# Two transformer layers with attention, low-rank feed-forward and routed experts

A Trainium2 kernel in Tile, and a series of changes to it. Each change is traced through the code, then its result is given.

The first loop walks 16 units of eight score blocks, running causal softmax attention while queued `feed_forward` steps and projections are slotted between blocks. TensorE writes PSUM banks that `dealt` shares out by tag, and ScalarE or VectorE copies them out to SBUF. Steps left over when that loop ends go into `sides` and run inside the second layer's loop over 128 items, where `weigh` exponentiates distance scores, `gather` sums over eight items and `settle` normalises. The last part routes tokens to experts through DRAM rows and combines the results. Tile adds the semaphores and gives each tag's slots out in the order of first writes.

## The inputs

The reference program's inputs, by name, type and shape:

~~~text
L0_attn_x: float32 [2, 1024, 128]
L0_attn_Wq: float32 [16, 64, 128]
L0_attn_bq: float32 [16, 64]
L0_attn_Wk: float32 [16, 64, 128]
L0_attn_bk: float32 [16, 64]
L0_attn_Wv: float32 [16, 64, 128]
L0_attn_bv: float32 [16, 64]
L0_attn_proj: float32 [1024, 128]
L0_ffn_W: float32 [128, 128]
L0_ffn_Wp: float32 [32, 128]
L0_ffn_bp: float32 [32]
L0_ffn_sim: float32 [32, 4]
L0_ffn_temp: float32 [1]
L0_ffn_Wd0: float32 [1, 128]
L0_ffn_Wu0: float32 [128, 1]
L0_ffn_Wd1: float32 [2, 128]
L0_ffn_Wu1: float32 [128, 2]
L0_ffn_Wd2: float32 [4, 128]
L0_ffn_Wu2: float32 [128, 4]
L0_ffn_Wd3: float32 [8, 128]
L0_ffn_Wu3: float32 [128, 8]
L1_attn_W_k: float32 [128, 128]
L1_attn_W_v: float32 [128, 128]
L1_attn_W_o: float32 [128, 128]
L1_ffn_Wr1: float32 [128, 32]
L1_ffn_br1: float32 [32]
L1_ffn_Wr2: float32 [32, 8]
L1_ffn_br2: float32 [8]
L1_ffn_Ws1: float32 [128, 512]
L1_ffn_bs1: float32 [512]
L1_ffn_Ws2: float32 [512, 128]
L1_ffn_bs2: float32 [128]
L1_ffn_We1: float32 [8, 128, 512]
L1_ffn_be1: float32 [8, 512]
L1_ffn_We2: float32 [8, 512, 128]
L1_ffn_be2: float32 [8, 128]
~~~

## The kernel

This version passes the check below. Parts that the changes do not touch are left out, as marked.

~~~python
import math
from contextlib import ExitStack, contextmanager
import concourse.bass as bass
import concourse.tile as tile
from concourse import mybir
from concourse.masks import make_identity
from concourse._compat import with_exitstack
FP = mybir.dt.float32
AF = mybir.ActivationFunctionType
ALU = mybir.AluOpType
AX = mybir.AxisListType
P = 128
EPS = 1e-5
NEG = -1e30
@with_exitstack
def two_layers(ctx: ExitStack, tc: tile.TileContext, a: dict, out: bass.AP):
    nc = tc.nc
    V, S, G, T = nc.vector, nc.scalar, nc.gpsimd, nc.tensor
    B, SEQ, D = a["L0_attn_x"].shape
    H, DH, _ = a["L0_attn_Wq"].shape
    NC = H * DH // P
    NB = SEQ // P
    NT = B * NB
    TOK = B * SEQ
    NG = TOK // 512
    ranks = [a[f"L0_ffn_Wd{i}"].shape[0] for i in range(4)]
    roff = [sum(ranks[:i]) for i in range(4)]
    NR = sum(ranks)
    NP = a["L0_ffn_Wp"].shape[0]
    H1, DK = 16, 8
    NE, _, I = a["L1_ffn_We1"].shape
    NF = I // P
    NH = a["L1_ffn_Wr1"].shape[1]
    const = ctx.enter_context(tc.tile_pool(name="const", bufs=1))
    xnp = ctx.enter_context(tc.tile_pool(name="xnp", bufs=2))
    work = ctx.enter_context(tc.tile_pool(name="work", bufs=3))
    small = ctx.enter_context(tc.tile_pool(name="small", bufs=4))
    banks = {}
    @contextmanager
    def dealt(waits="pool", **tags):
        assert sum(n * size for n, size in tags.values()) == 8
        with tc.tile_pool(name="ps", bufs=1, space=bass.MemoryType.PSUM, reuse_waits=waits) as pool:
            banks.update(pool=pool, tags=tags)
            yield
    def bank(tag):
        n, size = banks["tags"][tag]
        return banks["pool"].tile([P, size, 512], FP, tag=tag, name=f"{tag}p", bufs=n)
    def big():
        return bank("big")
    def tr():
        return bank("tr").rearrange("p o (j q) -> p (o j) q", q=P)
    def acc():
        return bank("acc").rearrange("p o (j q) -> p (o j) q", q=P)
    def mm(o, lhsT, rhs, start=True, stop=True):
        T.matmul(o, lhsT=lhsT, rhs=rhs, start=start, stop=stop)
    def bcast(ap, axis, shape):
        return ap.unsqueeze(axis).to_broadcast(list(shape))
    x = const.tile([P, NT, D], FP, name="x")
# ... lines 59 to 62 left out
    ident = const.tile([P, P], FP, name="ident")
    make_identity(nc, ident)
    NS = (2 * SEQ + NE * (P - 1)) // P
    dram = ctx.enter_context(tc.tile_pool(name="dram", bufs=1, space=bass.MemoryType.DRAM))
    rows = [dram.tile([SEQ, D], FP, name=f"rows{b}") for b in range(B)]
    given = [dram.tile([NS * P, D], FP, name=f"given{b}") for b in range(B)]
    def rsqrt_parts(y, v, least, op):
        c = small.tile(list(v.shape), FP, tag="rsq", name="rsq")
        def bound():
            V.tensor_scalar(c, v, least, None, op)
        def guess():
            S.activation(y, c, AF.Ln)
            S.activation(y, y, AF.Exp, scale=-0.5)
        def refine():
            V.tensor_tensor(c, c, y, ALU.mult)
            V.tensor_tensor(c, c, y, ALU.mult)
            V.tensor_scalar(c, c, -0.5, 1.5, ALU.mult, ALU.add)
            V.tensor_tensor(y, y, c, ALU.mult)
        return bound, guess, refine
    def rsqrt(*of):
        for part in rsqrt_parts(*of):
            part()
    def layernorm_T():
        xnT = xnp.tile([P, TOK], FP, tag="xnT", name="xnT")
        for g in range(NG):
            mv = small.tile([P, 4, 2], FP, tag="mv", name="mv")
            for j in range(4):
                st = small.tile([P, V.BN_STATS_DIM], FP, tag="st", name="st")
                V.bn_stats(st, x[:, 4 * g + j, :])
                V.bn_aggr(mv[:, j, :], st)
            rstd = small.tile([P, 4], FP, tag="rstd", name="rstd")
            rsqrt(rstd, mv[:, :, 1], EPS, ALU.add)
            t = tr()
            for j in range(4):
                xn = work.tile([P, D], FP, tag="xn", name="xn")
# ... lines 98 to 104 left out
    def transposed(dst, src):
        n, m = src.shape
        t = tr()
        T.transpose(t[:m, 0, :n], src, ident[:n, :n])
        V.tensor_copy(dst, t[:m, 0, :n])
    wkT = const.tile([P, D], FP, name="wkT")
    m2 = const.tile([P, D], FP, name="m2")
    iota = const.tile([P, 1, NE], FP, name="iota")
    for e in range(NE):
        G.memset(iota[:, :, e : e + 1], float(NE - e))
    wr1 = const.tile([P, NH], FP, name="wr1")
    br1 = const.tile([NH, 1], FP, name="br1")
    wr2 = const.tile([NH, NE], FP, name="wr2")
    br2 = const.tile([P, 1, NE], FP, name="br2")
    be1 = const.tile([P, (NE + 1) * NF], FP, name="be1")
    be2 = const.tile([NE + 1, D], FP, name="be2")
    NQ = H1 // 4
    pre = ExitStack()
    pp0 = pre.enter_context(tc.tile_pool(name="pre", bufs=1, side="right"))
    left = [pp0.tile([P, NB, H1, 32], FP, name="left0")]
    right = [pp0.tile([P, 4, H1, 32], FP, name="right0")]
    lT, rT = [[pp0.tile([P, SEQ], FP, name="lT00")]], [[pp0.tile([P, SEQ], FP, name="rT00")]]
    flat = lambda side, part: side.rearrange("p n h k -> p (n h) k")[:, :, part]
    def fill(side, eng, one):
        eng.memset(flat(side, slice(DK, 32)), 0.0)
        eng.memset(flat(side, slice(one, one + 1)), 1.0)
    def prepare(b, c, one, copies, scratch):
        n = b * NB + 4 * c
        L, R = left[b][:, 4 * c : 4 * c + 4], right[c]
        w = {}
        def sides():
            qp = one()
            for j in range(4):
                mm(qp[:, j, :], xn2T[:, bass.ts(n + j, P)], wkT)
            q3 = qp.rearrange("p j (h k) -> p (j h) k", k=DK)
            copies[0](flat(L, slice(0, DK)), q3)
            (S.mul if copies[1] is S.copy else V.tensor_scalar_mul)(flat(R, slice(0, DK)), q3, 2.0)
            w["sq"] = scratch()
            G.tensor_tensor(w["sq"], flat(L, slice(0, DK)), flat(L, slice(0, DK)), ALU.mult)
        def squares():
            nsq = small.tile([P, 4 * H1], FP, tag="nsq", name="nsq", bufs=1)
            V.tensor_reduce(nsq, w["sq"], AX.X, ALU.add, negate=True)
            V.tensor_copy(flat(L, slice(DK + 1, DK + 2)), nsq.unsqueeze(2))
            copies[1](flat(R, slice(DK, DK + 1)), nsq.unsqueeze(2))
        def turn(g, k, one=one):
            src, dst = ((L, lT[b][g]), (R, rT[b][g]))[k]
            t = one()
            for j in range(4):
                T.transpose(t[:, j, :], src[:, j, 4 * g : 4 * g + 4, :].rearrange("p h k -> p (h k)"), ident)
            copies[k](dst[:, c * 512 : (c + 1) * 512], t.rearrange("p j q -> p (j q)"))
        return sides, squares, lambda *of: lambda: turn(*of)
    mid = ctx.enter_context(ExitStack())
    side = mid.enter_context(tc.tile_pool(name="side", bufs=1))
    W = NR + 4 + NP
    wall = side.tile([P, D + W], FP, name="wall")
    brow = side.tile([P, 1, W], FP, name="brow")
    wu = side.tile([P, 2, D], FP, name="wu")
    G.memset(wu, 0.0)
    downs = [side.tile([P, P], FP, name=f"down{i}") for i in range(2)]
    for d in downs:
        G.memset(d, 0.0)
    spare = [acc]
    with ExitStack() as l0:
        wp = l0.enter_context(tc.tile_pool(name="l0w", bufs=1))
        wqkvT = wp.tile([P, 3, H * DH], FP, name="wqkvT")
        RH = SEQ // H
        M2 = H // 2
        assert 2 * DH == P and 2 * RH == P and NC == NB and NB == 8
        proj = wp.tile([P, M2, D], FP, name="proj")
        bz = wp.tile([P, H], FP, name="bz")
        bqk = wp.tile([P, 2 * NC], FP, name="bqk")
        mask = wp.tile([P, SEQ], FP, name="mask")
# ... lines 177 to 183 left out
        qkv = l0.enter_context(tc.tile_pool(name="qkv", bufs=3))
        zp = l0.enter_context(tc.tile_pool(name="zp", bufs=3))
        early = l0.enter_context(ExitStack())
        early.enter_context(dealt(big=(2, 2), tr=(2, 1), acc=(2, 1)))
        stage = early.enter_context(tc.tile_pool(name="stage", bufs=1))
        nat = []
        for i, k in enumerate("qkv"):
            w = stage.tile([P, NC, D], FP, name=f"nat_{k}")
# ... lines 192 to 196 left out
        bnat = stage.tile([2 * NC, P], FP, name="bnat")
# ... lines 198 to 202 left out
        vnat = stage.tile([H, 2, DH], FP, name="vnat")
# ... lines 204 to 211 left out
        for k, src in names.items():
            raw[k] = stage.tile(list(src.shape), FP, name=f"raw_{k}")
            nc.gpsimd.dma_start(raw[k], src)
        raw["wd"] = stage.tile([NR, D], FP, name="raw_wd")
        raw["wu"] = stage.tile([P, P], FP, name="raw_wu")
# ... lines 217 to 224 left out
        simI = stage.tile([NP, 4 + NP], FP, name="simI")
        nc.gpsimd.dma_start(simI[:, :4], a["L0_ffn_sim"])
        bp = stage.tile([NP, 1], FP, name="bp")
        nc.gpsimd.dma_start(bp, a["L0_ffn_bp"].unsqueeze(1))
        temp = stage.tile([P, 1], FP, name="temp")
# ... lines 230 to 234 left out
        raw["be1"] = stage.tile([(NE + 1) * NF, P], FP, name="raw_be1")
# ... lines 236 to 240 left out
        xn2T = xnp.tile([P, TOK], FP, tag="xnT", name="xn2T")
# ... lines 242 to 248 left out
        def small_weights():
# ... lines 250 to 260 left out
            sq = stage.tile([NP, 4], FP, name="simsq")
            V.tensor_tensor(sq, sim, sim, ALU.mult)
            ones = stage.tile([NP, P], FP, name="ones")
# ... lines 264 to 266 left out
            colscale = stage.tile([P, 4], FP, name="colscale")
# ... lines 268 to 281 left out
            wvT = stage.tile([P, D], FP, name="wvT")
            woT = stage.tile([P, D], FP, name="woT")
            transposed(wvT, raw["wv"])
            transposed(woT, raw["wo"])
            bd = stage.tile([P, D], FP, name="bd")
            t = tr()
            mm(t[:, 0, :], wvT, wkT)
            V.tensor_scalar(bd, t[:, 0, :], 1.0 / math.sqrt(DK), None, ALU.mult)
            bd3 = bd.rearrange("p (h k) -> p h k", k=DK)
            G.affine_select(
                out=bd3, in_=bd3, compare_op=ALU.is_ge, fill=0.0, base=0,
                pattern=[[-DK, H1], [0, DK]], channel_multiplier=1,
            )
            G.affine_select(
                out=bd3, in_=bd3, compare_op=ALU.is_ge, fill=0.0, base=DK - 1,
                pattern=[[DK, H1], [0, DK]], channel_multiplier=-1,
            )
            t = tr()
            mm(t[:, 0, :], bd, woT)
            V.tensor_copy(m2, t[:, 0, :])
        SC = 1.0 / math.sqrt(DH)
        def project(unit):
            b, c = divmod(unit["n"], NC)
            q = unit["q"] = qkv.tile([P, NB, 2, DH], FP, tag="q", name="q")
            k = unit["k"] = qkv.tile([P, SEQ], FP, tag="k", name="k")
            v = unit["v"] = qkv.tile([P, NB, P], FP, tag="v", name="v", bufs=4)
            cols = bass.ts(c, P)
            def heads(which, xs):
                t = acc().rearrange("p j q -> p (j q)")
                for hh in range(2):
                    hs = slice(hh * DH, (hh + 1) * DH)
                    mm(t[hs, :], wqkvT[:, which, c * P + hh * DH : c * P + (hh + 1) * DH], xs)
                return t
            def do_q(j, xs):
                t = heads(0, xs)
                S.activation(
                    q[:, 4 * j : 4 * j + 4].rearrange("p i r u -> p i u r"),
                    t.rearrange("p (i u r) -> p i u r", r=2, u=DH),
                    AF.Identity, bias=bqk[:, c : c + 1], scale=-SC,
                )
            def do_k(j, xs):
                t = heads(1, xs)
                V.tensor_scalar(k[:, bass.ts(j, 512)], t, bqk[:, NC + c : NC + c + 1], None, ALU.add)
            def do_v(j, xs):
                t = acc()
                for i in range(4):
                    for half in range(2):
                        hs = slice(half * DH, (half + 1) * DH)
                        mm(t[hs, i, :], xs[:, i * P + half * DH : i * P + (half + 1) * DH], wqkvT[:, 2, cols])
                S.copy(v[:, 4 * j : 4 * j + 4, :], t)
            out = []
            for f in (do_q, do_k, do_v):
                for j in range(SEQ // 512):
                    xs = xnT[:, b * SEQ + j * 512 : b * SEQ + (j + 1) * 512]
                    out.append(lambda f=f, j=j, xs=xs: f(j, xs))
            return out
        def scores(it):
            i, unit = it["i"], it["unit"]
            n = (i + 1) * P
            it["sc"] = [bank("sc").rearrange("p c q -> p (c q)")[:, :n] for hh in range(2)]
            for o in range(0, n, 512):
                w = min(512, n - o)
                for hh in range(2):
                    hs = slice(hh * DH, (hh + 1) * DH)
# ... lines 346 to 349 left out
        def weigh(it):
            n = (it["i"] + 1) * P
            it["sum"] = small.tile([P, 2], FP, tag="sums", name="sums")
            it["p"] = []
            for hh in range(2):
                nmax = small.tile([P, 1], FP, tag="nmax", name="nmax")
                p = pp.tile([P, SEQ], FP, tag=f"p{hh}", name=f"p{hh}")
                V.tensor_tensor_reduce(
                    out=p[:, :n], in0=it["sc"][hh], in1=mask[:, SEQ - n :],
                    scale=1.0, scalar=-NEG, op0=ALU.add, op1=ALU.min, accum_out=nmax,
                )
                S.activation(
                    p[:, :n], p[:, :n], AF.Exp, bias=nmax, scale=-1.0,
                    accum_out=it["sum"][:, hh : hh + 1],
                )
                it["p"].append(p)
        def divide(it):
            n = (it["i"] + 1) * P
            r = small.tile([P, 2], FP, tag="rz", name="rz")
            V.reciprocal(r, it["sum"])
            for hh in range(2):
                p = it["p"][hh]
                G.tensor_scalar(p[:, :n], p[:, :n], r[:, hh : hh + 1], SC, ALU.mult, ALU.mult)
        def flip(it, *heads):
            i, g = it["i"], it["i"] // 2
            group = it["group"]
            for hh in heads:
                if i % 2 == 0:
                    group["pT", hh] = tp.tile(
# ... lines 379 to 387 left out
        def keep(it, hh):
            i = it["i"]
            copy = (V.tensor_copy, S.copy)[hh]
            copy(
                it["group"]["pT", hh][:, : i + 1, i % 2].rearrange("p j r u -> p r j u"), it["t", hh]
            )
        def attend(group):
            g, unit = group["g"], group["unit"]
            v = unit["v"]
            z = zs[:, 256 * (g // 2) : 256 * (g // 2) + 256]
            def head(hh):
                for j in range(2 * g + 2):
                    i0 = max(0, j - 2 * g)
                    for r in range(2):
                        mm(
                            z[r * DH : (r + 1) * DH, hh * P + i0 * DH : (hh + 1) * P],
                            v[:, j, hh * DH : (hh + 1) * DH],
                            group["pT", hh][:, j, i0:, r, :],
                            start=j == 0, stop=j == 2 * g + 1,
                        )
            def leave():
                zT, c = unit["zT"], unit["n"] % NC
                V.tensor_tensor(
                    zT[:, :, :, 16 * g : 16 * g + 16].rearrange("p m h q -> p h q m"),
                    z.rearrange("p (h q m) -> p h q m", h=2, m=M2),
                    bz[:, 2 * c : 2 * c + 2].unsqueeze(2).unsqueeze(3).to_broadcast([P, 2, 16, M2]), ALU.add,
                )
                if g == 3:
                    ends.append(unit)
            if g < 2:
                return [lambda: (head(0), head(1), leave())]
            return [lambda: head(0), lambda: (head(1), leave())]
# ... lines 420 to 429 left out
        def measure(pair, j):
            st = small.tile([P, V.BN_STATS_DIM], FP, tag="st", name="st")
            V.bn_stats(st, x[:, pair["n0"] + j, :])
            V.bn_aggr(pair["mv"][:, j, :], st)
        def normed(pair, both):
            n0 = pair["n0"]
            def first():
                pair["mv"] = small.tile([P, 2, 2], FP, tag="mv2", name="mv2")
                measure(pair, 0)
            def start():
                measure(pair, 1)
                pair["rstd"] = small.tile([P, 2], FP, tag="rstd2", name="rstd2")
                pair["parts"] = rsqrt_parts(pair["rstd"], pair["mv"][:, :, 1], EPS, ALU.add)
                pair["parts"][0]()
            def guess():
                pair["parts"][1]()
            def end():
                pair["parts"][2]()
                xn = pair["xn"] = side.tile([P, 2, D], FP, tag="xn2", name="xn2", bufs=2)
                for j in range(2):
                    G.tensor_scalar(
                        xn[:, j, :], x[:, n0 + j, :], pair["mv"][:, j, 0:1], pair["rstd"][:, j : j + 1],
                        ALU.subtract, ALU.mult,
                    )
            return ([first] if both else []) + [start, guess, end]
        def turned(xs, dst):
            t = spare[0]()
            for j in range(xs.shape[1]):
                for half in range(2):
                    hs = slice(half * DH, (half + 1) * DH)
                    mm(t[hs, j, :], xs[:, j, hs], ident)
            S.copy(dst, t[:, : xs.shape[1], :].rearrange("p j q -> p (j q)"))
        def tokens(lhsT, rhs, n, tag):
# ... lines 463 to 467 left out
            o = side.tile([P, 2, n], FP, tag=tag, name=tag)
# ... lines 469 to 471 left out
        def feed_forward(n0):
            pair = {"n0": n0}
            pair["mv"] = small.tile([P, 2, 2], FP, tag="mv2", name="mv2")
            x2 = x[:, n0 : n0 + 2, :]
            def turn():
                xT = pair["xT"] = side.tile([P, 2 * P], FP, tag="xT", name="xT")
                turned(pair["xn"], xT)
            def project():
                pair["o"] = tokens(lambda j: pair["xT"][:, bass.ts(j, P)], lambda j: wall, D + W, "o")
            def split():
                o = pair["o"]
                G.tensor_tensor(x2, x2, o[:, :, :D], ALU.add)
                r = pair["r"] = side.tile([P, 2, W], FP, tag="r", name="r")
                G.tensor_tensor(r, o[:, :, D:], brow.to_broadcast([P, 2, W]), ALU.add)
                p2 = pair["p2"] = side.tile([P, 2, NP], FP, tag="p2", name="p2")
                G.tensor_tensor(p2, r[:, :, NR + 4 :], r[:, :, NR + 4 :], ALU.mult)
            def rank():
                red = pair["red"] = small.tile([P, 2], FP, tag="red2", name="red2")
                V.tensor_reduce(red, pair["p2"], AX.X, ALU.add)
                pair["norm"] = small.tile([P, 2], FP, tag="norm2", name="norm2")
                pair["parts"] = rsqrt_parts(pair["norm"], red, 1e-24, ALU.max)
                pair["parts"][0]()
            def guess_norm():
                pair["parts"][1]()
            def scale():
                pair["parts"][2]()
                lg = pair["lg"] = small.tile(s2, FP, tag="lg2", name="lg2")
                V.tensor_tensor(lg, pair["r"][:, :, NR : NR + 4], bcast(pair["norm"], 2, s2), ALU.mult)
            def order():
                lg = pair["lg"]
                top = small.tile([P, 2], FP, tag="top2", name="top2")
                hot = pair["hot"] = small.tile(s2, FP, tag="hot2", name="hot2")
                V.tensor_reduce(top, lg, AX.X, ALU.max)
                V.tensor_tensor(hot, lg, bcast(top, 2, s2), ALU.is_equal)
                V.tensor_tensor(lg, lg, bcast(top, 2, s2), ALU.subtract)
            def soften():
                S.activation(pair["lg"], pair["lg"], AF.Exp)
            def choose():
                red, hot, lg, r = pair["red"], pair["hot"], pair["lg"], pair["r"]
                V.tensor_tensor(hot, hot, iota[:, :, :4].to_broadcast(s2), ALU.mult)
# ... lines 512 to 514 left out
                V.tensor_reduce(red, lg, AX.X, ALU.add)
                V.reciprocal(red, red)
                V.tensor_tensor(hot, hot, bcast(red, 2, s2), ALU.mult)
            def weight():
                hot, r = pair["hot"], pair["r"]
                d = pair["d"] = downs[(n0 // 2) % 2]
# ... lines 521 to 526 left out
            def turn_down():
                dT = pair["dT"] = side.tile([P, P], FP, tag="dT", name="dT")
                turned(pair["d"].unsqueeze(1), dT)
            def up():
                pair["u"] = tokens(lambda j: pair["dT"], lambda j: wu[:, j, :], D, "u")
            def add():
                G.tensor_tensor(x2, x2, pair["u"], ALU.add)
            def turn_again():
                turned(pair["xn"], xn2T[:, n0 * P : (n0 + 2) * P])
            start, guess, end = normed(pair, False)
            first2, start2, guess2, end2 = normed(pair, True)
            plan = [
                (4, start), (5, guess), (6, end), (14, turn), (17, project), (17, split), (18, rank),
                (19, guess_norm), (20, scale), (22, order), (23, soften), (24, choose), (24, weight),
                (25, turn_down), (29, up), (29, add), (30, first2), (32, start2), (33, guess2), (34, end2),
                (37, turn_again),
            ]
            firsts = (guess, turn, project, guess_norm, soften, turn_down, up, guess2, turn_again)
            return pair, [(at, f in firsts, f) for at, f in plan]
        def scratch():
            q = qkv.tile([P, NB, 2, DH], FP, tag="q", name="sq").rearrange("p i r u -> p (i r u)")
            return q[:, : 4 * H1 * DK].rearrange("p (n k) -> p n k", k=DK)
        def ahead():
            assert not later
            right.append(
                xnp.tile([P, TOK], FP, tag="xnT", name="right1").rearrange("p (n h k) -> p n h k", n=4, h=H1)
            )
            fill(right[1], G, DK + 1)
            (sides0, squares0, turn0), (sides1, squares1, turn1) = [
                prepare(0, c, acc, (S.copy, S.copy), scratch) for c in range(2)
            ]
            turns.extend([turn0, turn1])
            return [sides0, lambda: (squares0(), sides1()), lambda: (squares1(), turn0(0, 0)())] + [
                turn0(0, 1), turn1(0, 0), turn1(0, 1)
            ]
        units = [{"n": n} for n in range(B * NC)]
        for unit in units:
            groups = [{"g": g, "unit": unit} for g in range(NB // 2)]
            unit["items"] = [{"unit": unit, "group": groups[i // 2], "i": i} for i in range(NB)]
        items = []
        for n in range(-1, len(units)):
            for i in range(4):
                if n >= 0:
                    items.append(units[n]["items"][4 + i])
                if n + 1 < len(units):
                    items.append(units[n + 1]["items"][i])
        transposed(bz, vnat.rearrange("h r d -> h (r d)"))
        V.tensor_scalar(bz, bz, SC, None, ALU.mult)
        V.tensor_scalar(bqk[:, :NC], bqk[:, :NC], -SC, None, ALU.mult)
        small_weights()
        early.close()
        pp = l0.enter_context(tc.tile_pool(name="pp", bufs=3))
        tp = l0.enter_context(tc.tile_pool(name="tp", bufs=1))
        l0.enter_context(dealt(sc=(2, 2), flip=(1, 2), z=(1, 1), acc=(1, 1)))
        for piece in project(units[0]):
            piece()
        zs = bank("z")[:, 0, :]
        longs, shorts, later, ends = [], [], [], []
        LAG = 2
# ... lines 586 to 595 left out
        while n < len(items) + LAG or longs or shorts or ends or later:
# ... lines 597 to 599 left out
            if it and it["i"] == 0:
                u = it["unit"]["n"]
                it["unit"]["zT"] = zp.tile([P, M2, 2, RH], FP, tag="zT", name="zT")
                later += project(units[u + 1]) if u + 1 < len(units) else ahead()
            both = old and old["i"] < 4
            if old:
                flip(old, *range(1 + both))
                keep(old, 0)
            if 1 <= n <= len(items):
                divide(items[n - 1])
            if it:
                scores(it)
            if old:
                if not both:
                    flip(old, 1)
                keep(old, 1)
            for first, f in now:
                if first:
                    f()
            if it:
                weigh(it)
            for first, f in now:
                if not first:
                    f()
            if shorts and (not it or it["i"] >= 4):
                shorts.pop(0)()
            if longs and (not it or it["i"] < 4 or it["unit"] is units[-1]):
                longs.pop(0)()
            if ends and (not it or it["i"] == 2 or it["unit"] is units[-1]):
                unit = ends.pop(0)
                finish(unit)
                if unit["n"] % 2 == 0:
                    pair, plan = feed_forward(unit["n"])
                    events.setdefault(n + 6, []).append((False, lambda pair=pair: measure(pair, 0)))
                else:
                    for at, first, f in plan:
                        events.setdefault(n + at, []).append((first, f))
            elif later and not (it and it["i"] == 5):
                later.pop(0)()
            if old and old["i"] % 2:
                (longs if old["i"] >= 4 else shorts).extend(attend(old["group"]))
            n += 1
    sides = [f for at in sorted(events) for first, f in sorted(events[at], key=lambda e: not e[0])]
    def first_max(hot, top, l, red, shape):
        V.tensor_reduce(top, l, AX.X, ALU.max)
        V.tensor_tensor(hot, l, bcast(top, 2, shape), ALU.is_equal)
        V.tensor_tensor(hot, hot, iota[:, :, : shape[2]].to_broadcast(shape), ALU.mult)
        V.tensor_reduce(red, hot, AX.X, ALU.max)
        V.tensor_tensor(hot, hot, bcast(red, 2, shape), ALU.is_equal)
# ... lines 649 to 651 left out
    def route(b, one, rp, cst):
# ... lines 653 to 655 left out
        new = lambda k, shape, dt=FP: r.setdefault(k, rp.tile(shape, dt, name=f"{k}_{b}"))
        tokens = lambda c: slice((n0 + 4 * c) * P, (n0 + 4 * c + 4) * P)
        def stats(c):
            mv = r["mv"] if c else new("mv", [P, NB, 2])
            for j in range(4 * c, 4 * c + 4):
                st = small.tile([P, V.BN_STATS_DIM], FP, tag="st", name="st")
                V.bn_stats(st, x[:, n0 + j, :])
                V.bn_aggr(mv[:, j, :], st)
        def bound():
            new("rstd", [P, NB])
            r["parts"] = rsqrt_parts(r["rstd"], r["mv"][:, :, 1], EPS, ALU.add)
            r["parts"][0]()
        def guess():
            r["parts"][1]()
        def refine():
            r["parts"][2]()
            new("xn", [P, NB, D])
# ... lines 673 to 682 left out
        def turn(c):
            if not xnT1:
                xnT1.append(xnp.tile([P, TOK], FP, tag="xnT", name="xnT1"))
            t = one()
            for j in range(4):
                T.transpose(t[:, j, :], r["xn"][:, 4 * c + j, :], ident)
            V.tensor_copy(xnT1[0][:, tokens(c)], t.rearrange("p j q -> p (j q)"))
        def hidden(c):
            t = one().rearrange("p j q -> p (j q)")
            mm(t[:NH, :], wr1, xnT1[0][:, tokens(c)])
            hT = r["hT"] = rp.tile([NH, 512], FP, tag="rh", name="rh", bufs=1)
            V.tensor_scalar(hT, t[:NH, :], br1, 0.0, ALU.add, ALU.max)
# ... lines 695 to 702 left out
        def gates():
            lg, red = r["lg"], new("red", [P, NB])
            V.tensor_reduce(red, lg, AX.X, ALU.max)
            V.tensor_tensor(lg, lg, bcast(red, 2, s8), ALU.subtract)
        def soften():
            S.activation(r["lg"], r["lg"], AF.Exp)
        def divide():
            lg, red = r["lg"], r["red"]
            V.tensor_reduce(red, lg, AX.X, ALU.add)
            V.reciprocal(red, red)
            V.tensor_tensor(lg, lg, bcast(red, 2, s8), ALU.mult)
        def best():
            lg = r["lg"]
            first_max(new("hot0", s8), new("top0", [P, NB]), lg, r["red"], s8)
            V.scalar_tensor_tensor(
                lg.rearrange("p n e -> p (n e)"), r["hot0"].rearrange("p n e -> p (n e)"), -4.0,
                lg.rearrange("p n e -> p (n e)"), ALU.mult, ALU.add,
            )
        def second():
            first_max(new("hot1", s8), new("top1", [P, NB]), r["lg"], r["red"], s8)
            m = new("m", [P, NB + 1, NE])
            V.memset(m[:, NB:, :], 0.0)
            V.tensor_tensor(m[:, :NB, :], r["hot0"], r["hot1"], ALU.add)
        def rank():
            m = r["m"].rearrange("p n e -> p (n e)")
            t = one().rearrange("p j q -> p (j q)")[:, : (NB + 1) * NE]
            mm(t, cst["before"], m, stop=False)
            for s in range(1, NB + 1):
                mm(t[:, s * NE :], cst["ones"], m[:, : (NB + 1 - s) * NE], start=False, stop=s == NB)
            V.tensor_copy(new("rk", [P, NB + 1, NE]).rearrange("p n e -> p (n e)"), t)
# ... lines 733 to 745 left out
        def slots():
            at = new("at", [P, 2, NB])
            for k in range(2):
                V.tensor_tensor(r["cmp"], r[f"hot{k}"], r["rk"][:, :NB, :], ALU.mult)
                V.tensor_reduce(at[:, k, :], r["cmp"], AX.X, ALU.add)
            V.tensor_copy(new("idx", [P, 2, NB], mybir.dt.int32), at)
# ... lines 752 to 762 left out
        def numbers():
            ge = r["ge"]
            V.tensor_tensor(ge[:, :, :NS], ge[:, :, :NS], ge[:, :, 1:], ALU.subtract)
            less = new("less", [P, NC2])
            V.tensor_tensor(less, cst["token"].rearrange("p k n -> p (k n)"), r["place"], ALU.subtract)
            V.tensor_tensor(ge[:, :, :NS], ge[:, :, :NS], bcast(less, 2, [P, NC2, NS]), ALU.mult)
            new("hot", [P, NC2, P])
        def mark(i0):
            for i in range(i0, i0 + 4):
                V.tensor_scalar(
                    r["hot"][:, i, :], cst["lane"], r["place"][:, i : i + 1], None, ALU.is_equal
                )
        def table():
            t = one().rearrange("p j q -> p (j q)")[:, :NS]
            for i in range(NC2):
                mm(t, r["hot"][:, i, :], r["ge"][:, i, :NS], start=i == 0, stop=i == NC2 - 1)
            V.tensor_scalar(
                new("from", [P, NS], mybir.dt.int32), t, cst["token"][:, 0, 0:1], float(P), ALU.add, ALU.add
            )
        def fetch(q):
            xs = r.setdefault("xs", {})[q] = shared["rp"].tile([P, 4, D], FP, tag="xs", name="xs", bufs=3)
            for j in range(min(4, NS - 4 * q)):
                G.indirect_dma_start(
                    out=xs[:, j, :], out_offset=None, in_=rows[b][:, :],
                    in_offset=bass.IndirectOffsetOnAxis(ap=r["from"][:, 4 * q + j : 4 * q + j + 1], axis=0),
                )
        r["fetch"] = fetch
        def owners():
# ... lines 791 to 796 left out
            V.tensor_reduce(e, g, AX.X, ALU.add)
            V.tensor_scalar(new("row", [1, NS], mybir.dt.int32), e, float(EW), None, ALU.mult)
        def differ():
            V.tensor_tensor(r["top1"], r["top1"], r["top0"], ALU.subtract)
        def soften_two():
            S.activation(r["top1"], r["top1"], AF.Exp, scale=0.5)
        def weights():
            a0, a1 = r["top0"], r["top1"]
            V.tensor_scalar(a0, a1, 1.0, None, ALU.add)
            V.reciprocal(a0, a0)
            V.tensor_tensor(a1, a1, a0, ALU.mult)
            w9 = new("w9", [P, NB, NE + 1])
# ... lines 809 to 812 left out
        def turn_weights(c):
            t = one()
            for j in range(4):
                T.transpose(t[: NE + 1, j, :], r["w9"][:, 4 * c + j, :], ident)
            V.tensor_copy(new(f"wt{c}", [NE + 1, 4, P]), t[: NE + 1])
        cut = lambda g, *of: [lambda c=c: g(c) for c in of]
        f = cut(stats, 0, 1) + [bound, guess, refine] + cut(normal, 0, 1)
        for c in range(2):
            f += [lambda c=c, g=g: g(c) for g in (turn, hidden, logits)]
        f += [gates, soften, divide, best, second, rank, place, slots, tiles, numbers]
        f += cut(mark, 0, 4, 8, 12) + [table, owners]
        f += [differ, soften_two, weights] + cut(turn_weights, 0, 1)
        return r, f
    spare[0] = tr
    def aside():
        sides.pop(0)()
    late = ctx.enter_context(tc.tile_pool(name="late", bufs=1))
    EW = I + NF * D + NF
    wx = late.tile([P, NE, EW], FP, name="wx")
    ws1 = late.tile([P, I], FP, name="ws1")
    ws2 = late.tile([P, NF, D], FP, name="ws2")
    cst = {
        k: late.tile(shape, FP, name=k) for k, shape in (
# ... lines 836 to 839 left out
    def constants():
# ... lines 841 to 849 left out
        )
        count = lambda t, pattern, base, step: G.iota(
            t, pattern=pattern, base=base, channel_multiplier=step, allow_small_or_imprecise_dtypes=True
        )
# ... lines 854 to 857 left out
    with ExitStack() as l1:
        lp = l1.enter_context(tc.tile_pool(name="l1", bufs=1))
        ep = l1.enter_context(tc.tile_pool(name="ep", bufs=3))
        left.append(lp.tile([P, NB, H1, 32], FP, name="left1"))
        fill(left[1], G, DK)
        first = ExitStack()
        fq = first.enter_context(tc.tile_pool(name="first", bufs=1, side="right"))
        for k, sT in (("l", lT), ("r", rT)):
            sT[0] += [fq.tile([P, SEQ], FP, name=f"{k}T0{g}") for g in range(1, NQ)]
            sT.append([lp.tile([P, SEQ], FP, name=f"{k}T1{g}") for g in range(NQ)])
# ... lines 868 to 874 left out
        nc.sync.dma_start(ws2, a["L1_ffn_Ws2"].rearrange("(f p) c -> p f c", p=P))
        l1.enter_context(dealt("tile", big=(3, 2), tr=(1, 1), acc=(1, 1)))
        def weigh(it):
            b, g, half, tt = it["at"]
            e = ep.tile([P, 4, 512], FP, tag="e", name="e", bufs=2)
            sc = [big(), big()]
            for h in range(4):
                r = slice(h * 32, (h + 1) * 32)
                mm(sc[h // 2][:, h % 2, :], lT[b][g][r, bass.ts(tt, P)], rT[b][g][r, bass.ts(half, 512)])
            for pr in range(2):
                S.activation(e[:, 2 * pr : 2 * pr + 2, :], sc[pr], AF.Exp, scale=1.0 / math.sqrt(DK))
            it["e"] = e
        state = {}
        def gather(it):
            b, g, half, tt = it["at"]
            if tt == 0:
                state["c"] = acc()
# ... lines 892 to 897 left out
            if tt == NB - 1:
                cs = ep.tile([P, 4, P], FP, tag="cs", name="cs", bufs=2)
                V.tensor_copy(cs, state["c"])
                return cs
            return None
        ctxs = {}
        def settle(it, cs):
            b, g, half, _ = it["at"]
            t = tr()
            for j in range(4):
                T.transpose(t[:, j, :], cs[:, j, :], ident)
            t4 = t.rearrange("p j (h k) -> p (j h) k", k=32)
            r = small.tile([P, 16, 1], FP, tag="rc", name="rc")
            V.reciprocal(r, t4[:, :, DK : DK + 1])
            if g == 0:
                ctxs[b, half] = ep.tile([P, 4, NQ, 4 * DK], FP, tag="ctx", name="ctx", bufs=2)
            cx = ctxs[b, half]
            V.tensor_tensor(
                cx[:, :, g, :].rearrange("p j (h k) -> p j h k", k=DK),
                t.rearrange("p j (h k) -> p j h k", k=32)[:, :, :, :DK],
                r.rearrange("p (j h) o -> p j h o", h=4).to_broadcast([P, 4, 4, DK]),
                ALU.mult,
            )
            if g == NQ - 1:
                t = tr()
                for j in range(4):
                    T.transpose(t[:, j, :], cx[:, j].rearrange("p g k -> p (g k)"), ident)
                cT = ep.tile([P, 4, P], FP, tag="cT", name="cT", bufs=1)
# ... lines 926 to 928 left out
                    mm(o4[:, j, :], cT[:, j, :], m2)
                n = b * NB + 4 * half
                V.tensor_tensor(x[:, n : n + 4, :], o4, x[:, n : n + 4, :], ALU.add)
        soon = [turns[c](g, k, tr) for g in range(1, NQ) for c in range(2) for k in range(2)]
        rest = [constants]
        for c in range(2):
            sides1, squares1, turns1 = prepare(
                1, c, tr, (V.tensor_copy, V.tensor_copy),
                lambda: ep.tile([P, 4 * H1, DK], FP, tag="cs", name="sq", bufs=2),
            )
            rest += [sides1, squares1] + [
                lambda t=(turns1(g, 0), turns1(g, 1)): (t[0](), t[1]()) for g in range(NQ)
            ]
        items = [
            {"at": (b, g, half, tt)}
            for b in range(B)
            for g in range(NQ)
            for half in range(SEQ // 512)
            for tt in range(NB)
        ]
        routed = {}
        def biases():
            V.tensor_copy(
                wx[:, :, I + NF * D :], be1[:, : NE * NF].rearrange("p (e f) -> p e f", e=NE)
            )
        done = None
        pieces = []
        for n in range(len(items) + 2):
            if n == len(items) // 2 + 1:
                first.close()
                pre.close()
                r0 = ctx.enter_context(tc.tile_pool(name="r0", bufs=1, side="right"))
                routed[0], pieces = route(0, tr, r0, cst)
                pieces += [biases, lambda: routed[0]["fetch"](0), lambda: routed[0]["fetch"](1)]
            if n < len(items):
                weigh(items[n])
            if done is not None:
                settle(*done)
                done = None
            elif sides or soon:
                for _ in range(min(2, len(sides))):
                    aside()
                if soon:
# ... lines 972 to 980 left out
    with ExitStack() as f1:
        f1.enter_context(dealt(up=(4, 1), tr=(2, 1), acc=(2, 1)))
        fp = f1.enter_context(tc.tile_pool(name="f1", bufs=1))
        oview = out.rearrange("b (n p) e -> p (b n) e", p=P)
        hidden = f1.enter_context(tc.tile_pool(name="hidden", bufs=2))
# ... lines 986 to 991 left out
        def stage(job):
            if "g" not in job:
# ... lines 994 to 997 left out
                w = job["w"] = fp.tile([P, EW], FP, tag="w", name="w", bufs=4)
                V.tensor_copy(w, wxf[:, bass.ds(row, EW)])
        def turn(job):
            if "g" not in job and job["t"] % 4 == 0:
                xs = routed[job["b"]]["xs"][job["t"] // 4]
                n = min(4, NS - job["t"])
                t = tr()
                for j in range(n):
                    T.transpose(t[:, j, :], xs[:, j, :], ident)
                xsT = returned["xsT"] = fp.tile([P, 4, P], FP, tag="xsT", name="xsT", bufs=2)
                V.tensor_copy(xsT[:, :n, :], t[:, :n, :])
            if "g" not in job:
                job["x"] = returned["xsT"][:, job["t"] % 4, :]
        def up(job):
            if "g" in job:
                h = job["h"] = hidden.tile([P, NF, 512], FP, tag="h", name="h")
# ... lines 1014 to 1017 left out
            else:
                w = job["w"]
                h = job["h"] = hidden.tile([P, NF, P], FP, tag="hs", name="hs", bufs=3)
# ... lines 1021 to 1027 left out
        def down(job):
            h = job["h"]
            if "g" in job:
# ... lines 1031 to 1039 left out
                o = fp.tile([P, 4, D], FP, tag="out", name="out", bufs=2)
# ... lines 1041 to 1050 left out
            if t % 4 == 3 or t == NS - 1:
                q, n = t - t % 4, t % 4 + 1
                y = fp.tile([P, 4, D], FP, tag="y", name="y", bufs=3)
# ... lines 1054 to 1057 left out
        def fetch(b, j):
            y = returned[b, j] = fp.tile([P, 2, D], FP, tag="back", name="back", bufs=4)
            for k in range(2):
                G.indirect_dma_start(
                    out=y[:, k, :], out_offset=None, in_=given[b][:, :],
                    in_offset=bass.IndirectOffsetOnAxis(ap=routed[b]["idx"][:, k, j : j + 1], axis=0),
                )
        def combine(b, j):
            for k in range(2):
                V.scalar_tensor_tensor(
                    x[:, b * NB + j, :], returned[b, j][:, k, :], routed[b][f"top{k}"][:, j : j + 1],
                    x[:, b * NB + j, :], ALU.mult, ALU.add,
                )
# ... lines 1071 to 1073 left out
        NQS = -(-NS // 4)
# ... lines 1075 to 1105 left out
_INS = [
# ... lines 1107 to 1113 left out
def kernel(**inputs):
# ... lines 1115 to 1121 left out
    for name in _INS:
        v = _np.ascontiguousarray(inputs[name])
        arrays[f"in_{name}_dram"] = v
        args[name] = nc.dram_tensor(
# ... lines 1126 to 1128 left out
    out = nc.dram_tensor("out_0_dram", shape, _mybir.dt.from_np(_np.dtype("float32")), kind="ExternalOutput").ap()
# ... lines 1130 to 1134 left out
~~~

## The check

Each version is built for the chip and then run in the instruction-level simulator with its race detector on. The run must end, and the outputs must be finite and agree with the reference within bounds. A version can fail by a data race (a PSUM bank conflict among them), a semaphore race, a deadlock, NaN or inf, wrong values, a read of memory that it has not written, or a refusal by the build. The simulator fills memory that was never written with NaN and refuses most reads of bytes that still belong to an earlier tile. Tile gives a tile its slot at its first write; tiles of one tag take their slots in the order in which the code first writes them, while other ready work may be reordered; a deadlock over slots is found when the kernel is built.

## Change 1, to the kernel above

~~~diff
--- before.py
+++ after.py
@@ -146,13 +146,13 @@
             V.tensor_reduce(nsq, w["sq"], AX.X, ALU.add, negate=True)
             V.tensor_copy(flat(L, slice(DK + 1, DK + 2)), nsq.unsqueeze(2))
             copies[1](flat(R, slice(DK, DK + 1)), nsq.unsqueeze(2))
-        def turn(g, k, one=one):
+        def turn(g, k):
             src, dst = ((L, lT[b][g]), (R, rT[b][g]))[k]
             t = one()
             for j in range(4):
                 T.transpose(t[:, j, :], src[:, j, 4 * g : 4 * g + 4, :].rearrange("p h k -> p (h k)"), ident)
             copies[k](dst[:, c * 512 : (c + 1) * 512], t.rearrange("p j q -> p (j q)"))
-        return sides, squares, lambda *of: lambda: turn(*of)
+        return sides, squares, lambda g, k: lambda: turn(g, k)
     mid = ctx.enter_context(ExitStack())
     side = mid.enter_context(tc.tile_pool(name="side", bufs=1))
     W = NR + 4 + NP
@@ -321,7 +321,7 @@
                 )
             def do_k(j, xs):
                 t = heads(1, xs)
-                V.tensor_scalar(k[:, bass.ts(j, 512)], t, bqk[:, NC + c : NC + c + 1], None, ALU.add)
+                S.activation(k[:, bass.ts(j, 512)], t, AF.Identity, bias=bqk[:, NC + c : NC + c + 1])
             def do_v(j, xs):
                 t = acc()
                 for i in range(4):
@@ -536,10 +536,10 @@
             start, guess, end = normed(pair, False)
             first2, start2, guess2, end2 = normed(pair, True)
             plan = [
-                (4, start), (5, guess), (6, end), (14, turn), (17, project), (17, split), (18, rank),
-                (19, guess_norm), (20, scale), (22, order), (23, soften), (24, choose), (24, weight),
-                (25, turn_down), (29, up), (29, add), (30, first2), (32, start2), (33, guess2), (34, end2),
-                (37, turn_again),
+                (4, start), (5, guess), (6, end), (8, turn), (9, project), (9, split), (10, rank),
+                (11, guess_norm), (12, scale), (14, order), (15, soften), (16, choose), (16, weight),
+                (18, turn_down), (21, up), (21, add), (22, first2), (24, start2), (25, guess2), (30, end2),
+                (32, turn_again),
             ]
             firsts = (guess, turn, project, guess_norm, soften, turn_down, up, guess2, turn_again)
             return pair, [(at, f in firsts, f) for at, f in plan]
@@ -929,7 +929,7 @@
                     mm(o4[:, j, :], cT[:, j, :], m2)
                 n = b * NB + 4 * half
                 V.tensor_tensor(x[:, n : n + 4, :], o4, x[:, n : n + 4, :], ALU.add)
-        soon = [turns[c](g, k, tr) for g in range(1, NQ) for c in range(2) for k in range(2)]
+        soon = [turns[c](g, k) for g in range(1, NQ) for c in range(2) for k in range(2)]
         rest = [constants]
         for c in range(2):
             sides1, squares1, turns1 = prepare(
~~~

It drops the bank argument from `turn`, so the `soon` turns draw from the allocator given to `prepare`, moves the bias add of `do_k` to `S.activation`, and shifts most `feed_forward` plan steps earlier. Two things are to be checked: whether the single `acc` bank can serve the `soon` turns and `state["c"]` without a circular wait, and whether every rescheduled step follows the steps whose tiles it reads.

In the second layer `acc=(1, 1)` gives one slot. `ahead` calls `prepare(0, c, acc, ...)`, so each of the 12 `soon` turns writes four transposes there and frees it by one `S.copy`. `state["c"]` holds it for eight items, until `V.tensor_copy(cs, state["c"])`. Group `g` opens at item 16g, so no sum spans two groups. The list's order and each turn's place before the first `weigh` of its group are untouched, so the only sum that a turn for `g` can wait on is one of a smaller `g`, which needs nothing from it. That sum's other matmuls may run ahead, so the slot passes on.

The plan runs `end` 6, `turn` 8, `project` and `split` 9, `rank` 10, `guess_norm` 11, `scale` 12, `order` 14, `soften` 15, `choose` and `weight` 16, `turn_down` 18, `up` and `add` 21, `first2` 22, `start2` 24, `guess2` 25, `end2` 30, `turn_again` 32. Flagged steps go first, so `project` precedes `split` and `up` precedes `add`. Unit 7 finishes at unit 9's item 2, 44 passes before `ahead` at unit 15's item 0, so 32 suffices for `xn2T`.

Verdict: it passes the check.

Result: the version passed the check.

## Change 2, on top of change 1

~~~diff
--- before.py
+++ after.py
@@ -639,7 +639,7 @@
             if old and old["i"] % 2:
                 (longs if old["i"] >= 4 else shorts).extend(attend(old["group"]))
             n += 1
-    sides = [f for at in sorted(events) for first, f in sorted(events[at], key=lambda e: not e[0])]
+    sides = [e for at in sorted(events) for e in sorted(events[at], key=lambda e: not e[0])]
     def first_max(hot, top, l, red, shape):
         V.tensor_reduce(top, l, AX.X, ALU.max)
         V.tensor_tensor(hot, l, bcast(top, 2, shape), ALU.is_equal)
@@ -823,9 +823,13 @@
         f += cut(mark, 0, 4, 8, 12) + [table, owners]
         f += [differ, soften_two, weights] + cut(turn_weights, 0, 1)
         return r, f
-    spare[0] = tr
+    spare[:] = tr, V.tensor_copy
     def aside():
-        sides.pop(0)()
+        for _ in range(min(3, len(sides))):
+            first, f = sides.pop(0)
+            f()
+            if first:
+                return
     late = ctx.enter_context(tc.tile_pool(name="late", bufs=1))
     EW = I + NF * D + NF
     wx = late.tile([P, NE, EW], FP, name="wx")
~~~

It keeps the `first` flag with each entry of `sides`, lets `aside` run up to three entries and stop after a flagged one, and stores `tr` and `V.tensor_copy` in `spare`. Two things are to be checked: whether every consumer of `sides` and `spare` fits the new contents, and whether the leftover steps still run in dependency order and fill `xn2T` before `prepare`'s matmuls read it.

Each entry of `events` is a pair `(first, f)`, and `aside` now unpacks it with `first, f = sides.pop(0)`. The loop fixes its count by `min(2, len(sides))` before calling `aside`. If the first call empties the list, the second finds `range(min(3, len(sides)))` empty and pops nothing. `spare[:] = tr, V.tensor_copy` makes the list two long; `turned` calls `spare[0]()`, which is still `tr`, and frees that bank with its own `S.copy`.

`sorted(events)` and the stable sort on `not e[0]` give the same sequence, and `pop(0)` keeps it. Thus `project` stays ahead of `split`, `up` ahead of `add`, and `end2` at 30 ahead of `turn_again` at 32, which writes `xn2T`. A call on a non-empty list runs one to three entries, so a pass that drains `sides` takes two to six where the version it starts from took two, until the list runs out. No step moves later. The branch `elif sides or soon:` can give way sooner only once `sides` is empty, and then every `turn_again` stands before the matmuls of `sides1`.

Verdict: it passes the check.

Result: the version passed the check.

## Change 3, on top of change 1

~~~diff
--- before.py
+++ after.py
@@ -146,13 +146,13 @@
             V.tensor_reduce(nsq, w["sq"], AX.X, ALU.add, negate=True)
             V.tensor_copy(flat(L, slice(DK + 1, DK + 2)), nsq.unsqueeze(2))
             copies[1](flat(R, slice(DK, DK + 1)), nsq.unsqueeze(2))
-        def turn(g, k):
+        def turn(g, k, one=one):
             src, dst = ((L, lT[b][g]), (R, rT[b][g]))[k]
             t = one()
             for j in range(4):
                 T.transpose(t[:, j, :], src[:, j, 4 * g : 4 * g + 4, :].rearrange("p h k -> p (h k)"), ident)
             copies[k](dst[:, c * 512 : (c + 1) * 512], t.rearrange("p j q -> p (j q)"))
-        return sides, squares, lambda g, k: lambda: turn(g, k)
+        return sides, squares, lambda *of: lambda: turn(*of)
     mid = ctx.enter_context(ExitStack())
     side = mid.enter_context(tc.tile_pool(name="side", bufs=1))
     W = NR + 4 + NP
@@ -321,7 +321,7 @@
                 )
             def do_k(j, xs):
                 t = heads(1, xs)
-                S.activation(k[:, bass.ts(j, 512)], t, AF.Identity, bias=bqk[:, NC + c : NC + c + 1])
+                V.tensor_scalar(k[:, bass.ts(j, 512)], t, bqk[:, NC + c : NC + c + 1], None, ALU.add)
             def do_v(j, xs):
                 t = acc()
                 for i in range(4):
@@ -929,7 +929,7 @@
                     mm(o4[:, j, :], cT[:, j, :], m2)
                 n = b * NB + 4 * half
                 V.tensor_tensor(x[:, n : n + 4, :], o4, x[:, n : n + 4, :], ALU.add)
-        soon = [turns[c](g, k) for g in range(1, NQ) for c in range(2) for k in range(2)]
+        soon = [turns[c](g, k, tr) for g in range(1, NQ) for c in range(2) for k in range(2)]
         rest = [constants]
         for c in range(2):
             sides1, squares1, turns1 = prepare(
~~~

It restores the optional bank argument of `turn`, passes `tr` to the `soon` turns, and puts the bias add of `do_k` back on `V.tensor_scalar`, leaving the earlier `feed_forward` plan. Two things are to be checked: whether the single `tr` bank serves the `soon` turns, `settle` and `turned` without a circular wait, and whether `k` is complete, with its bias, before `scores` reads it.

The second layer deals `tr=(1, 1)`, one slot. A `soon` turn writes four transposes into it and empties it with one `S.copy`; `turned` writes its matmuls and empties it with `S.copy`. `settle` transposes `cs`, then `V.reciprocal` and `V.tensor_tensor` read the tile before its next `tr()`. In the printed lines each holder's inputs are SBUF tiles written earlier, and none asks for a second `tr` tile before its last read of the first. The slot therefore passes in code order, and no holder waits for a later one. `lambda *of` carries the third argument through to `one`.

`project` emits `do_q`, `do_k` and `do_v` for j = 0 and 1, and the two `do_k` pieces write columns 0 to 511 and 512 to 1023 of `k`, all of `SEQ`. Each `V.tensor_scalar` adds `bqk[:, NC + c : NC + c + 1]` over all 128 partitions. The pieces are queued at the preceding unit's item 0. Even for unit 1, whose item 0 comes only five passes later, pieces three and four have been popped before `scores` reads `k`; Tile orders that read after the vector write.

Verdict: it passes the check.

Result: the version passed the check.

## Change 4, on top of change 1

~~~diff
--- before.py
+++ after.py
@@ -908,7 +908,7 @@
                 T.transpose(t[:, j, :], cs[:, j, :], ident)
             t4 = t.rearrange("p j (h k) -> p (j h) k", k=32)
             r = small.tile([P, 16, 1], FP, tag="rc", name="rc")
-            V.reciprocal(r, t4[:, :, DK : DK + 1])
+            V.reciprocal(r, t4[:, :, DK + 2 : DK + 3])
             if g == 0:
                 ctxs[b, half] = ep.tile([P, 4, NQ, 4 * DK], FP, tag="ctx", name="ctx", bufs=2)
             cx = ctxs[b, half]
@@ -918,7 +918,10 @@
                 r.rearrange("p (j h) o -> p j h o", h=4).to_broadcast([P, 4, 4, DK]),
                 ALU.mult,
             )
-            if g == NQ - 1:
+            if g < NQ - 1:
+                return []
+            w = {}
+            def turn():
                 t = tr()
                 for j in range(4):
                     T.transpose(t[:, j, :], cx[:, j].rearrange("p g k -> p (g k)"), ident)
~~~

It makes `settle` take its reciprocal from column `DK + 2` of `t4`, return an empty list for the earlier groups, and wrap the last group's output work in a nested `turn`. Two things are to be checked: whether column `DK + 2` holds the softmax row sum for every head, and whether `turn` is executed for every `(b, half)` so that `x` receives the attention output.

`settle` views each head of `t` as 32 columns. Columns 0 to 7 feed the context, and the version it starts from divides by column 8, `DK`. That is the layout of `left`: `fill(left[1], G, DK)` sets columns 8 to 31 to 0.0 and then column 8 to 1.0 (the fill of `left[0]` is not printed, but `settle` reads column `DK` for both), so weighting by `e` makes column 8 the row sum. `squares` writes negated norms at `DK + 1`, column 9. `DK + 2` is column 10, which `fill` left at 0.0. A sum of finite weights times 0.0 is 0.0 for every token and head.

`V.reciprocal(r, t4[:, :, DK + 2 : DK + 3])` therefore divides by zero in all 16 entries per partition, and the `rc` tile is filled with infinities at the first `settle`, for `g == 0`.

A second fault lies behind it. At `g == NQ - 1` the output work sits in `def turn():`, and `settle` ends there without calling or returning it, so `x` gets no attention output. It is met later, because the first `rc` is written at group 0 and this branch belongs to group 3.

Verdict: it produces NaN or inf.

Result: the version produced NaN or inf.

~~~text
NonfiniteError: rc_8988 has 16384 nonfinite elements, 100%
~~~
